# A change to a kernel

A Trainium2 kernel in raw Bass. Each change is traced through the code before it is run; then its result is given, and at the end why.

## The inputs

The reference program's inputs, by name, type and shape:

~~~text
x: float32 [16, 256, 256]
ctx_768: float32 [16, 120, 192]
L0_attn_in_proj_w: float32 [4, 768, 256]
L0_attn_in_proj_b: float32 [4, 768]
L0_attn_out_proj_w: float32 [4, 256, 256]
L0_attn_out_proj_b: float32 [4, 256]
L0_attn_ffn1_w: float32 [4, 1024, 256]
L0_attn_ffn1_b: float32 [4, 1024]
L0_attn_ffn2_w: float32 [4, 256, 1024]
L0_attn_ffn2_b: float32 [4, 256]
L0_attn_ln1_w: float32 [4, 256]
L0_attn_ln1_b: float32 [4, 256]
L0_attn_ln2_w: float32 [4, 256]
L0_attn_ln2_b: float32 [4, 256]
L0_attn_final_w: float32 [256]
L0_attn_final_b: float32 [256]
L0_xattn_Wq: float32 [256, 256]
L0_xattn_bq: float32 [256]
L0_xattn_Wk: float32 [192, 256]
L0_xattn_bk: float32 [256]
L0_xattn_Wv: float32 [192, 256]
L0_xattn_bv: float32 [256]
L0_xattn_W1: float32 [256, 512]
L0_xattn_b1: float32 [512]
L0_xattn_W2: float32 [512, 256]
L0_xattn_b2: float32 [256]
L0_ffn_W1: float32 [8, 256, 1024]
L0_ffn_b1: float32 [8, 1024]
L0_ffn_W2: float32 [8, 1024, 256]
L0_ffn_b2: float32 [8, 256]
L0_ffn_Wr: float32 [256, 8]
L0_ffn_br: float32 [8]
~~~

## The kernel

This version passes the check below. Parts that the changes do not touch are left out, as marked.

~~~python
from contextlib import ExitStack
import concourse.bass as bass
from concourse import mybir
ALU = mybir.AluOpType
ACT = mybir.ActivationFunctionType
AX = mybir.AxisListType
F32 = mybir.dt.float32
F16 = mybir.dt.float16
BF16 = mybir.dt.bfloat16
P = 128
D = 256
KD = D // P
B, T = 16, 256
N_TOK = B * T
GT = 512
NG = N_TOK // GT
TT = GT // P
GB = GT // T
L = 4
H, HD = 16, 16
F = 1024
KF = F // P
C = 4
S, E_CTX = 120, 192
# ... lines 25 to 29 left out
R_MAX = 63
class Signal:
    def __init__(self, sem, per, unit=1):
        self.sem, self.per, self.unit = sem, per, unit
    def credit(self):
        return self.per * self.unit
    def after(self, n, k=None):
        k = self.per if k is None else k
        return n * (self.per * self.unit) + (self.per + k) * self.unit
# ... lines 39 to 41 left out
    def __init__(self, sem, per, unit=1, spent=None):
        self.sem, self.start = (spent.sem, spent.after(L * NG - 1)) if spent else (sem, 0)
# ... lines 44 to 50 left out
    last = None
# ... lines 52 to 58 left out
class NormBuffers:
    def __init__(self, sb, name, gate):
# ... lines 61 to 64 left out
        self.half = sb(f"{name}_half", [P, TT], mybir.dt.int32)
# ... lines 66 to 72 left out
def norm_root(dve, buf, steps, value):
# ... lines 74 to 81 left out
    dve.tensor_scalar(buf.half[:, :], buf.var[:, :].bitcast(mybir.dt.int32), 1, None,
                      ALU.logical_shift_right).then_inc(steps, 1)
    dve.wait_ge(steps, value(k + 2))
    dve.tensor_scalar(buf.root[0][:, :].bitcast(mybir.dt.int32), buf.half[:, :], -1.0, float(0x5F3759DF),
# ... lines 86 to 108 left out
def send_high(sp, high, QS, KS, m, queries, keys, done):
    for dst, tile, width, firsts in ((QS, 2 * m, queries, (0, 2)), (KS, 2 * m + 1, keys, (0, 1))):
        for first in firsts:
            sp.dma_start(dst[first:P:4, 4 * m:4 * m + 4, 0:width], high[:, tile, 0:width]).then_inc(done.sem, 16)
def send_low(sp, low, QS, KS, m, queries, keys, done):
    for dst, tile, width, first in ((QS, 2 * m, queries, 1), (KS, 2 * m + 1, keys, 2)):
        sp.dma_start(dst[first:P:4, 4 * m:4 * m + 4, 0:width], low[:, tile, 0:width]).then_inc(done.sem, 16)
def send_maximum(sp, mrow, QS, c, done):
    sp.dma_start(QS[R_MAX:P:P // 2, 2 * c:2 * c + 2, :], mrow[c % 2][:, :]).then_inc(done.sem, 16)
class CrossStart:
# ... lines 119 to 121 left out
    def __init__(self, sb, sem, shared, dram):
        self.shared, self.dram, self.x, self.z = shared, dram, shared["x"], shared["z"]
        self.w_half = shared["w_half"]
        assert KF2 * D == KD * F2
        at, self.views = 0, {}
# ... lines 127 to 140 left out
        self.half = sb("c_half_bits", [P, n], mybir.dt.int32)
        self.root = [sb(f"c_root{i}", [P, n], F32) for i in range(2)]
        def sig(name, per, unit=1):
            return Signal(sem("c_" + name), per, unit)
        self.s_const, self.s_w_in, self.s_w_hi, self.s_w_lo, self.s_qb, self.s_zeros = (
# ... lines 146 to 149 left out
        self.zf, self.mix, self.z1 = sig("zf", TT), sig("mix", 3), sig("z1", TT)
    def load_constants(self, sp):
        sp.dma_start(self.rows[:, :], self.dram["cross_rows"].partition_broadcast(P)).then_inc(self.s_const, 16)
        sp.dma_start(self.cols[:, :], self.dram["cross_cols"]).then_inc(self.s_const, 16)
        sp.dma_start(self.ctx32[:, :, :], self.dram["ctx"][:, :, 0:GB * S]).then_inc(self.ctx_in.sem, 16)
    def load_x0(self, sp, n):
        sp.dma_start(self.x0, self.dram["x"][n * GT:(n + 1) * GT].rearrange("(t p) d -> p t d", p=P))\
          .then_inc(self.x0_in.sem, 16)
    def load_weights(self, sp, i):
        if i > 0:
            sp.wait_ge(self.s_w_in, 16 * i)
        sp.dma_start(self.w_raw[i], self.dram["cross_weights"][:, slice(*self.SPLITS[i])]).then_inc(self.s_w_in, 16)
    def load_key_rows(self, sp):
        sp.wait_ge(self.s_const, 16 * 2)
        sp.dma_start(self.shared["KS"][3:P:4, :, :], self.dram["cross_key_rows"]).then_inc(self.s_const, 16)
# ... lines 165 to 173 left out
    def query_bias(self, dve):
        dve.wait_ge(self.s_const, 16 * 2)
        dve.tensor_scalar(self.qbias[:, :], self.cols[:, 0:4:2], HD ** -0.5, None, ALU.mult).then_inc(self.s_qb, 1)
# ... lines 177 to 181 left out
    def joint_root(self, dve, n):
        stats, mean_var, var, square, slope, half, root, rooted = (
            self.stats, self.mean_var, self.var, self.square, self.slope, self.half, self.root, self.rooted)
# ... lines 185 to 194 left out
        dve.tensor_scalar(half[:, :], var[:, :].bitcast(mybir.dt.int32), 1, None, ALU.logical_shift_right)\
           .then_inc(rooted.sem, 1)
        dve.wait_ge(rooted.sem, rooted.after(n, k + 2))
        dve.tensor_scalar(root[0][:, :].bitcast(mybir.dt.int32), half[:, :], -1.0, float(0x5F3759DF),
# ... lines 199 to 222 left out
    def sum_stats(self, dve, n):
        dve.wait_ge(self.mix.sem, self.mix.after(n))
# ... lines 225 to 231 left out
    def add_first(self, pool, n, i):
# ... lines 233 to 236 left out
        pool.wait_ge(self.mix.sem, self.mix.after(n, i))
        second, op = ((self.row["fw"], ALU.mult), (self.row["fb"], ALU.add), (None, ALU.add))[i]
        second = self.x0 if second is None else second.unsqueeze(1).to_broadcast([P, TT, D])
        pool.tensor_tensor(self.z[0][:, :, :], self.z[0][:, :, :], second, op).then_inc(self.mix.sem, 1)
def decoder(nc, sb, sem, psum, shared, dram):
    x, ident, ident16, QS, KS, VS = (shared[k] for k in ("x", "ident", "ident16", "QS", "KS", "VS"))
    W, M, SC, O = psum["W"], psum["M"], psum["S"], psum["O"]
    start = shared["start"]
    END_OF = L * NG - 1
    CH = 512
# ... lines 247 to 252 left out
    at = 0
# ... lines 254 to 256 left out
        at += k * cols
    NH32 = 4
    rows = shared["spare"][:, NH32 * GT:NH32 * GT + 2 * D].rearrange("p (i n) -> p i n", i=2)
    value_cols, value_cols_in = shared["value_cols"], shared["value_cols_in"]
    cols = sb("cols", [P, 20], F32)
    AHEAD_COLS = 8
    qbias = sb("qbias", [P, 2], F32)
# ... lines 264 to 270 stand in the diff
    QK = shared["QK"]
    qk32 = shared["qk32"]
    mx, mrow, PR, OTs, On, oT = (shared[k] for k in ("mx", "mrow", "PR", "OTs", "On", "oT"))
    rden = shared["rden"]
    h32 = shared["spare"][:, 0:NH32 * GT].rearrange("p (m n) -> p m n", m=NH32)
    hT = [sb(f"hT_{h}", [P, KF, GT], F16) for h in range(2)]
    def sig(name, per, unit=1):
        return Signal(sem("d_" + name), per, unit)
    s_const, s_rows, s_x_first, s_x = sem("d_const"), sem("d_rows_in"), sem("d_x_first"), sem("d_x_in")
    s_init, s_masks = sem("d_init"), sem("d_masks")
    raw_in, w_hi, w_lo = [sig(f"raw_in{i}", NCH // NRAW, 16) for i in range(NRAW)], sig("w_hi", NCH), sig("w_lo", NCH)
    ahead_in, qb_ready, row_in, back_in = sig("ahead_in", 1, 16), sig("qb_ready", 1), \
        [sig(f"row_in{i}", 1, 16) for i in range(2)], sig("back_in", 1, 16)
    ln1_steps, z1 = sig("ln1_steps", NORM_STEPS), sig("z1", TT)
    T1_ps, xh1, xf1, xl1 = sig("T1_ps", KD), sig("xh1", KD), sig("xf1", KD), sig("xl1", KD)
    V_ps, v_f = sig("V_ps", 2), sig("v_f", 2)
    QK_ps, qk_h, qk_f, qk_l = sig("QK_ps", 4), sig("qk_h", 4), sig("qk_f", 4), sig("qk_l", 4)
    heads_in = [sig(f"heads_in{m}", 6, 16) for m in range(2)]
    ST = 3
# ... lines 290 to 295 stand in the diff
    xb1, xb2 = sig("xb1", 1), sig("xb2", 1)
    ln2_steps, z2 = sig("ln2_steps", NORM_STEPS), sig("z2", TT)
    T2_ps, xh2, xf2, xl2 = sig("T2_ps", KD), sig("xh2", KD), sig("xf2", KD), sig("xl2", KD)
    H_ps, h_f, h_h = sig("H_ps", KF), sig("h_f", KF), sig("h_h", KF)
    h_l = [sig(f"h_l{i}", KF // 2) for i in range(2)]
    Y_ps, y_x = sig("Y_ps", TT), sig("y_x", TT)
    shared["spent"] = {"H_ps": H_ps, "h_f": h_f, "h_h": h_h, "h_l": h_l[0], "Y_ps": Y_ps, "y_x": y_x, "xo": xo,
# ... lines 303 to 313 left out
    def tiles_of(ahead, front, back, tail):
        a, f, b, t = ((lambda *x, on=on: [(stage, k) for stage, *ks in x for k in ks] if on else [])
                      for on in (ahead, front, back, tail))
# ... lines 317 to 364 left out
        at = n // NG * KD + k
        return value_cols[:, at:at + 1]
    def group(g, off):
        return (g + off) % NG if isinstance(g, int) else g + off
    block_ctx = ExitStack()
    block = block_ctx.enter_context(nc.Block())
    @block.sync
    def _(sp):
        for s in (*raw_in, ahead_in, *row_in, back_in, *heads_in, *m_in, start.x0_in, start.ctx_in):
            sp.sem_inc(s.sem, s.credit())
# ... lines 375 to 381 stand in the diff
            part_from_wait(sp, shared["sp_gate"])
            sp.wait_ge(qk_h.sem, qk_h.after(n, 2 * m + 2))
            send_high(sp, QK[0], QS, KS, m, GT, GT, heads_in[m])
        def heads_low(n, m):
            sp.wait_ge(S_ps.sem, S_ps.after(n - 1, 2 * ST * (m + 1)))
            part_from_wait(sp, shared["sp_gate"])
            sp.wait_ge(qk_l.sem, qk_l.after(n, 2 * m + 2))
            send_low(sp, QK[1], QS, KS, m, GT, GT, heads_in[m])
        def maximum(n, c):
            sp.wait_ge(mrow_in.sem, mrow_in.after(n, c + 1))
            send_maximum(sp, mrow, QS, c, m_in[c % 2])
        def raw(l, chunks):
            for i in chunks:
# ... lines 395 to 399 left out
                sp.dma_start(w_raw[i % NRAW][:, :], dram["weights"][bass.ds(l, 1), :, i * CH:(i + 1) * CH]
                             .rearrange("a p n -> (a p) n")).then_inc(raw_in[i % NRAW].sem, 16)
        def columns(l, part, done):
            sp.dma_start(cols[:, part], dram["cols"][bass.ds(l, 1), :, part].rearrange("a p c -> (a p) c"))\
# ... lines 404 to 411 left out
        def row(l, i):
            last = (xb1, xb2)[i]
            sp.wait_ge(last.sem, last.after(l * NG - 1))
            part_from_wait(sp, shared["sp_gate"])
            sp.dma_start(rows[:, i, :], dram["rows"][bass.ds(l, 1), i, :].rearrange("a n -> (a n)")
# ... lines 417 to 422 left out
        def body(kind, n, g, swap, l, ahead, front, back, tail):
# ... lines 424 to 431 left out
            if kind is PRE:
                sp.dma_start(QS[3:P:4, :, :], dram["query_rows"]).then_inc(s_rows, 16)
                sp.dma_start(KS[3:P:4, :, :], dram["key_rows"]).then_inc(s_rows, 16)
                sp.dma_start(x[:, TT:, :], xd[:, TT:]).then_inc(s_x, 16)
            if front:
                maximum(n, 2)
            if ahead:
# ... lines 439 to 444 left out
            if front:
                maximum(n, 3)
            if ahead:
# ... lines 448 to 450 left out
            if ahead:
# ... lines 452 to 460 left out
            if kind is TAIL:
# ... lines 462 to 464 left out
                sp.wait_ge(xb1.sem, xb1.after(END_OF))
                sp.wait_ge(xb2.sem, xb2.after(END_OF))
                start.load_weights(sp, 1)
            if kind is END:
                sp.wait_ge(start.mix.sem, start.mix.after(0))
                start.load_x0(sp, 1)
                for s in h_l:
# ... lines 472 to 475 left out
    def _(pe):
        for s in (T1_ps, V_ps, QK_ps, M_ps, MT_ps, S_ps, O_ps, OS_ps, OT_ps, OP_ps, T2_ps, H_ps, Y_ps):
            pe.sem_inc(s.sem, s.credit())
        pe.wait_ge(s_const, 16 * 2)
# ... lines 480 to 502 left out
        def diagonals(bank_pair, r, s, first, half):
            blocks = bank_pair[:, r * GT:(r + 1) * GT]
            if s < 2:
                at = first + half * HALF
                return blocks.rearrange("p (i k) -> p i k", i=2)[:, :, at:at + HALF]
            return blocks.rearrange("p (x k) -> p x k", x=4)[:, :, half * HALF:(half + 1) * HALF]
        def unit_columns(r, s):
            times = 2 if s < 2 else 4
            return ident_b[64 * r:64 * r + HALF, :].unsqueeze(1).to_broadcast([HALF, times, HALF])
        def row_scores(n, c, s):
            if c % 2 == 0 and s == 0:
                pe.wait_ge(heads_in[c // 2].sem, heads_in[c // 2].after(n))
            pe.wait_ge(mx_in.sem, mx_in.after(n, ST * c + s))
            for i, b in ((0, s), (1, s)) if s < 2 else ((0, 0), (0, 1), (1, 0), (1, 1)):
                q, keys, at = (b * T + P, T, i * T) if s < 2 else (b * T, P, i * T + b * P)
                for r in range(2):
                    pe.matmul(M[:, r * GT + at:r * GT + at + keys], QS[64 * r:64 * r + R_MAX, 2 * c + i, q:q + P],
                              KS[64 * r:64 * r + R_MAX, 2 * c + i, b * T:b * T + keys], start=at == 0, stop=False)
            for half in range(2):
                for r in range(2):
                    last = pe.matmul(diagonals(M, r, s, P, half), mask_q[64 * r:64 * r + HALF, half, :],
                                     unit_columns(r, s), start=False, stop=half == 1)
            last.then_inc(M_ps.sem, 1)
        def key_scores(n, c, s):
            if s == 0:
                pe.wait_ge(m_in[c % 2].sem, m_in[c % 2].after(n, c // 2 + 1))
            pe.wait_ge(p_in.sem, p_in.after(n, ST * c + s))
# ... lines 530 to 541 stand in the diff
            pe.wait_ge(mx_in.sem, mx_in.after(n, ST * (c + 1)))
            pe.matmul(bank[0:C * TT, 0:P], mx[c % 2].rearrange("p h t -> p (h t)"), ident16[:, :], start=True, stop=True)\
              .then_inc(MT_ps.sem, 1)
# ... lines 545 to 551 stand in the diff
                for u in range(C):
                    at = (u % 2) * GT + (u // 2) * T
                    pe.matmul(O[32 * u:32 * u + 32, b * T:(b + 1) * T], VS[:, 2 * b, C * c + u, :],
                              probs[:, b, at:at + T], start=True, stop=False)
                for u in range(C):
                    at = (u % 2) * GT + (u // 2) * T + b * P
                    last = pe.matmul(O[32 * u:32 * u + 32, b * T + P:(b + 1) * T], VS[:, 2 * b + 1, C * c + u, :],
                                     probs[:, 2, at:at + P], start=False, stop=True)
            last.then_inc(O_ps.sem, 1)
        def turn_outputs(kind, n, t):
# ... lines 562 to 564 left out
            for c in range(C):
# ... lines 566 to 581 left out
        def shrunk(kind, n, t):
            bank = free_tile(pe, kind, n, "Y", t)
            if t == 0:
                pe.wait_ge(h_h.sem, h_h.after(n - 2))
                for s in h_l:
# ... lines 587 to 589 left out
        def body(kind, n, g, swap, l, ahead, front, back, tail):
            if kind is PRE:
                pe.wait_ge(s_rows, 16 * 2)
                pe.wait_ge(s_masks, 1)
            if kind is HEAD:
                pe.wait_ge(s_init, 1)
            if front:
# ... lines 597 to 602 left out
            if front:
# ... lines 604 to 607 left out
            if front:
# ... lines 609 to 613 left out
            if ahead:
                pe.wait_ge(z1.sem, z1.after(n + 1))
                turn(kind, n, "T1", 0, T1_ps, z[0])
            if front:
# ... lines 618 to 623 left out
            if front:
                row_scores(n, 3, 0)
                key_scores(n, 1, 0)
            if ahead:
# ... lines 628 to 632 left out
            if front:
# ... lines 634 to 639 left out
            if ahead:
# ... lines 641 to 644 left out
            if front:
                key_scores(n, 1, 2)
                row_scores(n, 3, 2)
            if ahead:
# ... lines 649 to 651 left out
            if front:
# ... lines 653 to 661 left out
            if ahead:
                row_scores(n + 1, 0, 0)
            if front:
# ... lines 665 to 667 left out
            if ahead:
                queries_keys(kind, n, 3)
            if front:
                key_scores(n, 3, 0)
            if ahead:
# ... lines 673 to 675 left out
            if front:
                key_scores(n, 3, 1)
            if ahead:
                row_scores(n + 1, 0, 2)
            if front:
                attend(n, 2)
                key_scores(n, 3, 2)
            if ahead:
# ... lines 684 to 689 left out
            if ahead:
# ... lines 691 to 694 left out
            if ahead:
# ... lines 696 to 702 left out
            if ahead:
                turn_maxima(kind, n, n + 1, 1)
            if front:
# ... lines 706 to 710 left out
    def _(act):
        for s in (w_hi, xf1, xh1, v_f, qk_f, qk_h, mrow_in, p_in, o_in, oh, xf2, xh2, h_f, h_h):
# ... lines 713 to 736 left out
        def query_key(kind, n, m, out, done):
# ... lines 738 to 740 left out
            act.activation(out, tile(kind, "QK", m)[:, :], ACT.Identity, bias=bias,
                           scale=(HD ** -0.5 if query else 1.0) / WS).then_inc(done.sem, 1)
        def query_key_high(kind, n, m):
            if m == 0:
                act.wait_ge(heads_in[0].sem, heads_in[0].after(n - 1))
                act.wait_ge(heads_in[1].sem, heads_in[1].after(n - 1))
                act.wait_ge(qk_l.sem, qk_l.after(n - 1))
            query_key(kind, n, m, QK[0][:, m, :], qk_h)
        def query_key_full(kind, n, m):
            act.wait_ge(qk_l.sem, qk_l.after(n, m - 1))
            query_key(kind, n, m, qk32[:, m % 2, :], qk_f)
        def values(kind, n, k):
# ... lines 753 to 755 left out
            act.activation(VS[:, 2 * k:2 * k + 2, :, 0:HD],
# ... lines 757 to 779 left out
        def max_row(kind, n, c):
            act.wait_ge(MT_ps.sem, MT_ps.after(n, c + 1))
            act.wait_ge(m_in[c % 2].sem, m_in[c % 2].after(n, c // 2))
            act.activation(mrow[c % 2][:, :], tile(kind, "MT", c)[0:C * TT, 0:P], ACT.Copy).then_inc(mrow_in.sem, 1)
# ... lines 784 to 789 left out
        def gelu(kind, n, m):
            act.wait_ge(H_ps.sem, H_ps.after(n - 1, m + 1))
            if m >= NH32:
                act.wait_ge(h_l[0].sem, h_l[0].after(n - 1, m - NH32 + 1))
            else:
                act.wait_ge(h_l[1].sem, h_l[1].after(n - 2, m + 1))
            act.activation(h32[:, m % NH32, :], tile(kind, "H", m)[:, :], ACT.Gelu,
                           bias=cols[:, COL["f1b"] + m:COL["f1b"] + m + 1], scale=1.0 / WS).then_inc(h_f.sem, 1)
        def exps(n, c, s):
            if s == 0:
                act.wait_ge(O_ps.sem, O_ps.after(n, c - 1))
            act.wait_ge(S_ps.sem, S_ps.after(n, ST * c + s + 1))
            act.activation(PR[c % 2][:, s, :], SC[:, :], ACT.Exp).then_inc(p_in.sem, 1)
# ... lines 803 to 807 left out
        def body(kind, n, g, swap, l, ahead, front, back, tail):
            if kind is HEAD:
                act.wait_ge(s_init, 1)
            if front:
# ... lines 812 to 821 left out
            if ahead:
# ... lines 823 to 825 left out
            if front:
# ... lines 827 to 829 left out
            if ahead:
                norm1_high(kind, n + 1, 0)
            if front:
                exps(n, 1, 0)
            if ahead:
                norm1(kind, n + 1, 1)
                norm1_high(kind, n + 1, 1)
            if front:
# ... lines 838 to 840 left out
            if ahead:
# ... lines 842 to 848 left out
            if front:
                exps(n, 1, 2)
            if ahead:
# ... lines 852 to 854 left out
            if front:
# ... lines 856 to 863 left out
            if front:
# ... lines 865 to 868 left out
            if front:
                exps(n, 3, 0)
            if ahead:
# ... lines 872 to 874 left out
            if ahead:
                query_key_high(kind, n + 1, 3)
            if front:
# ... lines 878 to 891 left out
            if ahead:
# ... lines 893 to 901 left out
            if ahead:
# ... lines 903 to 905 left out
            if front:
# ... lines 907 to 917 left out
    def _(dve):
        for s in (w_lo, qb_ready, ln1_steps, z1, xl1, mx_in, rd_in, on_in, ol, xo, ln2_steps, z2, xl2, y_x, h_l[1],
# ... lines 920 to 928 left out
        def hidden_low(n, m):
# ... lines 930 to 933 left out
            dve.tensor_tensor(hT[1][:, m, :], h32[:, m % NH32, :], hT[0][:, m, :], ALU.subtract)\
               .then_inc(h_l[1].sem, 1)
        def query_bias(l):
            dve.wait_ge(ahead_in.sem, ahead_in.after(l))
            dve.tensor_scalar(qbias[:, :], cols[:, 0:4:2], HD ** -0.5, None, ALU.mult).then_inc(qb_ready.sem, 1)
# ... lines 939 to 947 left out
        def outputs(kind, n, t):
# ... lines 949 to 952 left out
            dve.reciprocal(rden[:, t, :], bank[:, :, HD]).then_inc(rd_in.sem, 1)
            dve.wait_ge(rd_in.sem, rd_in.after(n - 1, t + 1))
            dve.tensor_tensor(On[:, t, :].rearrange("p (h d) -> p h d", h=H), bank[:, :, 0:HD],
                              rden[:, t, :].unsqueeze(2).to_broadcast([P, H, HD]), ALU.mult)\
               .then_inc(on_in.sem, 1)
        def attended(kind, n, g, k):
            if k == 0:
                dve.wait_ge(xb1.sem, xb1.after(n - 1))
# ... lines 961 to 963 left out
        def shrunk(kind, n, g, t):
            if t == 0:
                dve.wait_ge(xb2.sem, xb2.after(n - 2))
# ... lines 967 to 985 left out
        def maxima(n, c, s):
            dve.wait_ge(M_ps.sem, M_ps.after(n, ST * c + s + 1))
            if s == 0:
                dve.wait_ge(MT_ps.sem, MT_ps.after(n, c - 1))
            if s < 2:
                out, src = mx[c % 2][:, :, 2 * s + 1], M[:, :].rearrange("p (h k) -> p h k", h=C)
            else:
                out = mx[c % 2][:, :, 0:TT:2]
                src = M[:, :].rearrange("p (h b k) -> p h b k", h=C, b=GB)
            dve.tensor_reduce(out, src, AX.X, ALU.max, negate=True).then_inc(mx_in.sem, 1)
        def body(kind, n, g, swap, l, ahead, front, back, tail):
            if kind is PRE:
                dve.wait_ge(s_x_first, 16)
                norm1(0, 0)
                dve.memset(VS[:, :, :, :], 1.0).then_inc(s_init, 1)
                dve.wait_ge(s_const, 16 * 2)
# ... lines 1002 to 1009 stand in the diff
                maxima(n, 2, 0)
            if back:
                outputs(kind, n, 0)
                outputs(kind, n, 1)
                outputs(kind, n, 2)
                outputs(kind, n, 3)
            if swap == 1:
                weights(l, "qkv")
            if front:
# ... lines 1019 to 1021 left out
            if front:
# ... lines 1023 to 1025 left out
            if ahead:
# ... lines 1027 to 1031 left out
            if front:
                maxima(n, 3, 0)
            if ahead:
# ... lines 1035 to 1038 left out
            if front:
# ... lines 1040 to 1042 left out
            if front:
# ... lines 1044 to 1055 left out
            if ahead:
# ... lines 1057 to 1059 left out
            if ahead:
# ... lines 1061 to 1063 left out
            if ahead:
# ... lines 1065 to 1069 left out
            if ahead:
# ... lines 1071 to 1093 left out
            if kind is TAIL:
                start.first_scaled(dve, 1)
                start.query_bias(dve)
                start.weights_low(dve, 0)
            if kind is END:
                start.weights_low(dve, 1)
        all_bodies(dve, body)
# ... lines 1101 to 1108 stand in the diff
            if m == 0:
                pool.wait_ge(heads_in[0].sem, heads_in[0].after(n - 1))
                pool.wait_ge(heads_in[1].sem, heads_in[1].after(n - 1))
            pool.tensor_tensor(QK[1][:, m, :], qk32[:, m % 2, :], QK[0][:, m, :], ALU.subtract).then_inc(qk_l.sem, 1)
        def hidden_low(n, m):
            pool.wait_ge(h_h.sem, h_h.after(n - 1, m + 1))
            pool.wait_ge(h_f.sem, h_f.after(n - 1, m + 1))
            if m == 0:
                pool.wait_ge(Y_ps.sem, Y_ps.after(n - 2))
            pool.tensor_tensor(hT[1][:, m, :], h32[:, m % NH32, :], hT[0][:, m, :], ALU.subtract).then_inc(h_l[0].sem, 1)
        def add_row(g, row, done):
            for t in range(TT):
                last = pool.tensor_tensor(x[:, bass.ds(g * TT + t, 1), :], x[:, bass.ds(g * TT + t, 1), :],
# ... lines 1122 to 1131 stand in the diff
                pool.wait_ge(z2.sem, z2.after(n - 1))
                add_row(group(g, -1), 1, xb2)
            if front:
                if swap == 2:
# ... lines 1136 to 1143 stand in the diff
                hidden_low(n, 2)
                hidden_low(n, 3)
            if kind is LAST:
                pool.wait_ge(start.s_const, 16 * 2)
                for i in range(3):
                    start.add_first(pool, 0, i)
            if kind is TAIL:
# ... lines 1151 to 1154 left out
def cross(nc, sb, sem, psum, shared, dram):
    x, ident, ident16, QS, KS, VS = (shared[k] for k in ("x", "ident", "ident16", "QS", "KS", "VS"))
    W, M, SC, O = psum["W"], psum["M"], psum["S"], psum["O"]
    QK, qk32, mx, mrow, PR, OTs, On, oT, rden = (
        shared[k] for k in ("QK", "qk32", "mx", "mrow", "PR", "OTs", "On", "oT", "rden"))
    weight, weight_ws = shared["expert_weight"], shared["expert_weight_ws"]
    xT_f32 = dram["xT_f32"]
# ... lines 1162 to 1176 left out
    def sig(name, per, unit=1):
        return Signal(sem("c_" + name), per, unit)
    s_const, s_w_in, s_w_hi, s_w_lo, s_qb = start.s_const, start.s_w_in, start.s_w_hi, start.s_w_lo, start.s_qb
    x0_in, ctx_in = start.x0_in, start.ctx_in
    zf, mix, z1, z1b = start.zf, start.mix, start.z1, sig("z1b", 1)
# ... lines 1182 to 1185 left out
    QK_ps, qk_f, qk_h, qk_l = sig("QK_ps", 4), sig("qk_f", 4), sig("qk_h", 4), sig("qk_l", 4)
    heads_in = [sig(f"heads_in{m}", 6, 16) for m in range(2)]
    CH = GB
    CS = 4 * S
    M_ps, mx_in = sig("M_ps", CH * C), sig("mx_in", CH * C)
    MT_ps, mrow_in = sig("MT_ps", C), sig("mrow_in", C)
    m_in = [sig(f"m_in{i}", C // 2, 16) for i in range(2)]
    S_ps, p_in, O_ps, o_in = sig("S_ps", CH * C), sig("p_in", CH * C), sig("O_ps", C), sig("o_in", C)
    OS_ps, rd_in, on_in = sig("OS_ps", TT), sig("rd_in", TT), sig("on_in", TT)
    OT_ps, oh, ol = sig("OT_ps", KD), sig("oh", KD), sig("ol", KD)
    H_ps, h_f, h_h, h_l = sig("H_ps", KF2), sig("h_f", KF2), sig("h_h", KF2), sig("h_l", KF2)
# ... lines 1197 to 1225 left out
        before = AT[stage, n, k] - R
# ... lines 1227 to 1234 left out
    def _(sp):
        for s in (*heads_in, *m_in, xT_out):
            sp.sem_inc(s.sem, s.credit())
        def load_x0(n):
            if n > 1:
                sp.wait_ge(mix.sem, mix.after(n - 1))
                sp.dma_start(x0[:, :, :], dram["x"][n * GT:(n + 1) * GT].rearrange("(t p) d -> p t d", p=P))\
                  .then_inc(x0_in.sem, 16)
        def load_context(n):
            if n > 0:
                sp.wait_ge(ctx_h.sem, ctx_h.after(n - 1))
                sp.wait_ge(ctx_l.sem, ctx_l.after(n - 1))
                sp.dma_start(ctx32[:, :, :], dram["ctx"][:, :, n * (GB * S):(n + 1) * (GB * S)])\
                  .then_inc(ctx_in.sem, 16)
        def heads_high(n, m):
# ... lines 1250 to 1252 left out
            send_high(sp, QK[0], QS, KS, m, GT, GB * S, heads_in[m])
        def heads_low(n, m):
            sp.wait_ge(S_ps.sem, S_ps.after(n - 1, 2 * CH * (m + 1)))
            part_from_wait(sp, shared["sp_gate"])
            sp.wait_ge(qk_l.sem, qk_l.after(n, 2 * m + 2))
            send_low(sp, QK[1], QS, KS, m, GT, GB * S, heads_in[m])
        def maximum(n, c):
            sp.wait_ge(mrow_in.sem, mrow_in.after(n, c + 1))
            send_maximum(sp, mrow, QS, c, m_in[c % 2])
# ... lines 1262 to 1267 left out
        def first_expert(i):
            sp.wait_ge(O_ps.sem, O_ps.after(NG - 1, C - 1 + i))
            sp.dma_start(expert_raw(shared, i), dram["expert_weights"][0, :, i * KD * F:(i + 1) * KD * F])\
# ... lines 1271 to 1298 left out
    def _(pe):
        for s in (T1_ps, V_ps, QK_ps, M_ps, MT_ps, S_ps, O_ps, OS_ps, OT_ps, H_ps, Y_ps, T2_ps, R_ps):
            pe.sem_inc(s.sem, s.credit())
        pe.wait_ge(s_const, 16 * 3)
# ... lines 1303 to 1320 left out
        def row_scores(n, c, b):
# ... lines 1322 to 1324 left out
            for q in range(2):
                for i in range(2):
                    for r in range(2):
                        at = r * GT + (2 * i + q) * S
                        last = pe.matmul(M[:, at:at + S],
                                         QS[64 * r:64 * r + R_MAX, 2 * c + i, b * T + q * P:b * T + (q + 1) * P],
                                         KS[64 * r:64 * r + R_MAX, 2 * c + i, b * S:(b + 1) * S], start=True, stop=True)
            last.then_inc(M_ps.sem, 1)
        def turn_maxima(n, c):
            bank = free_tile(pe, "MT", n, c)
            pe.wait_ge(mx_in.sem, mx_in.after(n, CH * (c + 1)))
            pe.matmul(bank[0:C * TT, 0:P], mx[c % 2].rearrange("p h t -> p (h t)"), ident16[:, :], start=True, stop=True)\
              .then_inc(MT_ps.sem, 1)
        def key_scores(n, c, b):
            if b == 0:
                pe.wait_ge(m_in[c % 2].sem, m_in[c % 2].after(n, c // 2 + 1))
            pe.wait_ge(p_in.sem, p_in.after(n, CH * c + b))
            for i in range(2):
                for r in range(2):
                    at = r * GT + i * T
                    last = pe.matmul(SC[0:S, at:at + T], KS[64 * r:64 * r + R_MAX + 1, 2 * c + i, b * S:(b + 1) * S],
                                     QS[64 * r:64 * r + R_MAX + 1, 2 * c + i, b * T:(b + 1) * T], start=True, stop=True)
            last.then_inc(S_ps.sem, 1)
        def attend(n, c):
            if c == 0:
                pe.wait_ge(v_f.sem, v_f.after(n))
            pe.wait_ge(p_in.sem, p_in.after(n, CH * (c + 1)))
            pe.wait_ge(o_in.sem, o_in.after(n, c))
            for b in range(GB):
                for u in range(C):
                    at = (u % 2) * GT + (u // 2) * T
                    last = pe.matmul(O[32 * u:32 * u + 32, b * T:(b + 1) * T], VS[0:S, 2 * (n % 2) + b, C * c + u, :],
                                     PR[c % 2][0:S, b, at:at + T], start=True, stop=True)
# ... lines 1358 to 1375 left out
        def turn_outputs(n, t):
# ... lines 1377 to 1379 left out
            for c in range(C):
# ... lines 1381 to 1389 left out
        def outputs(n, k):
# ... lines 1391 to 1394 left out
            if k == 0:
                pe.wait_ge(h_h.sem, h_h.after(n))
                pe.wait_ge(h_l.sem, h_l.after(n))
# ... lines 1398 to 1489 left out
    def _(act):
        for s in (ctx_h, xh1, v_f, qk_f, qk_h, mrow_in, p_in, o_in, oh, h_f, h_h, xh2, xf2, powers):
            act.sem_inc(s.sem, s.credit())
        act.wait_ge(s_const, 16 * 3)
# ... lines 1494 to 1504 left out
        def query_key(n, m, out, done):
# ... lines 1506 to 1508 left out
            act.activation(out[:, m % 2 if out is qk32 else m, 0:width], work("QK", n, m)[:, 0:width], ACT.Identity,
                           bias=qbias[:, m // 2:m // 2 + 1] if query else cols[:, m:m + 1],
                           scale=(HD ** -0.5 if query else 1.0) / WS).then_inc(done.sem, 1)
        def query_key_full(n, m):
            act.wait_ge(qk_l.sem, qk_l.after(n, m - 1))
# ... lines 1514 to 1518 left out
        def values(n, b):
            act.wait_ge(O_ps.sem, O_ps.after(n - 2))
            act.wait_ge(V_ps.sem, V_ps.after(n))
            act.activation(VS[0:S, 2 * (n % 2) + b, :, 0:HD],
                           work("V", n, 0)[0:S, b * D:(b + 1) * D].rearrange("p (h d) -> p h d", h=H),
                           ACT.Copy, scale=1.0 / WS).then_inc(v_f.sem, 1)
        def max_row(n, c):
            act.wait_ge(MT_ps.sem, MT_ps.after(n, c + 1))
            act.wait_ge(m_in[c % 2].sem, m_in[c % 2].after(n, c // 2))
            act.activation(mrow[c % 2][:, :], work("MT", n, c)[0:C * TT, 0:P], ACT.Copy).then_inc(mrow_in.sem, 1)
        def exps(n, c, b):
# ... lines 1530 to 1532 left out
            act.activation(PR[c % 2][0:S, b, :], SC[0:S, :], ACT.Exp).then_inc(p_in.sem, 1)
# ... lines 1534 to 1543 left out
        def hidden_full(n, m):
            act.wait_ge(H_ps.sem, H_ps.after(n, m + 1))
            act.wait_ge(h_l.sem, h_l.after(n - 1, m + 1))
            act.activation(h32[:, m, :], work("H", n, m)[:, :], ACT.Relu,
                           bias=cols[:, 4 + m:5 + m], scale=1.0 / WS).then_inc(h_f.sem, 1)
        def hidden_high(n, m):
            act.wait_ge(H_ps.sem, H_ps.after(n, m + 1))
            if m == 0:
                act.wait_ge(Y_ps.sem, Y_ps.after(n - 1))
                act.wait_ge(h_l.sem, h_l.after(n - 1))
# ... lines 1554 to 1675 left out
    def _(dve):
        for s in (xl1, mx_in, rd_in, on_in, ol, y_in, z2, xl2, route):
            dve.sem_inc(s.sem, s.credit())
        dve.wait_ge(s_const, 16 * 3)
# ... lines 1680 to 1694 left out
        def outputs(n, t):
# ... lines 1696 to 1699 left out
            dve.reciprocal(rden[:, t, :], bank[:, :, HD]).then_inc(rd_in.sem, 1)
# ... lines 1701 to 1838 left out
    def _(pool):
        for s in (ctx_l, qk_l, h_l, z1b):
            pool.sem_inc(s.sem, s.credit())
        pool.wait_ge(s_const, 16 * 3)
# ... lines 1843 to 1850 left out
        def hidden_low(n, m):
# ... lines 1852 to 1855 left out
            pool.tensor_tensor(hT[1][:, m, :], h32[:, m, :], hT[0][:, m, :], ALU.subtract).then_inc(h_l.sem, 1)
# ... lines 1857 to 1870 left out
        def query_key_low(n, m):
# ... lines 1872 to 1876 left out
            pool.tensor_tensor(QK[1][:, m, 0:width], qk32[:, m % 2, 0:width], QK[0][:, m, 0:width],
                               ALU.subtract).then_inc(qk_l.sem, 1)
# ... lines 1879 to 1937 left out
    at = shared["spare"][:, :].bitcast(F16)[:, h * PRODUCTS * GT:(h + 1) * PRODUCTS * GT]
    return at.rearrange("p (i n) -> p i n", i=PRODUCTS)
def expert_half(shared, h):
    at = (shared["QS"], shared["KS"])[h].rearrange("p j n -> p (j n)")[:, 0:PRODUCTS * QUARTER]
    return at.rearrange("p (i n) -> p i n", i=PRODUCTS)
def experts(nc, sb, sem, banks, shared, dram, out):
# ... lines 1944 to 1954 left out
    B = pair_blocks(shared)
# ... lines 1956 to 1979 left out
    h_f, h_h, h_l = (count(name, 4, of=name) for name in ("h_f", "h_h", "h_l"))
# ... lines 1981 to 2001 left out
    def _(sp):
        sp.dma_start(b1[:, :, :], dram["expert_b1"]).then_inc(s_b1, 16)
        def load_bias(e):
            wait(sp, bias_x, (e - 2) * NP + NP - 1)
            sp.dma_start(b2[e % 2][:, 0, :], dram["expert_b2"][e * D:(e + 1) * D].partition_broadcast(P))\
              .then_inc(b2_in[e % 2].sem, 16)
        def load_first(e):
# ... lines 2009 to 2012 left out
            sp.dma_start(expert_raw(shared, 0), dram["expert_weights"][e, :, 0:KD * F]).then_inc(raw_in[0].sem, 16)
        def load_second(e):
# ... lines 2015 to 2018 left out
            sp.dma_start(expert_raw(shared, 1), dram["expert_weights"][e, :, KD * F:]).then_inc(raw_in[1].sem, 16)
        def load_pair(p):
            for s in x_lo:
                wait(sp, s, p - 2)
            sp.dma_start(stage[:, :, :], dram["xT_f32"][:, :, p * 2 * GT:(p + 1) * 2 * GT]).then_inc(stage_in.sem, 16)
# ... lines 2024 to 2043 left out
    def _(pe):
# ... lines 2045 to 2064 left out
        def outputs(r, u):
# ... lines 2066 to 2076 left out
            if u % TT == 0:
                wait(pe, h_l, r, 3 if u == 0 else 4)
# ... lines 2079 to 2162 left out
    def _(dve):
# ... lines 2164 to 2185 left out
        def add(r, n):
# ... lines 2187 to 2193 left out
            if n in (1, 5, 4, 3):
                wait(dve, h_l, r - 2, {1: 1, 5: 2, 4: 3, 3: 4}[n])
# ... lines 2196 to 2316 left out
    def _(pool):
# ... lines 2318 to 2343 left out
        def low(r, j):
# ... lines 2345 to 2347 left out
            pool.tensor_tensor(hT[r % 2][1][:, f, part], h32[r % 2][:, j, :], hT[r % 2][0][:, f, part], ALU.subtract)\
                .then_inc(h_l.sem, 1)
# ... lines 2350 to 2362 left out
def build(nc, dram, out):
    with ExitStack() as ctx:
        def sem(name):
            return ctx.enter_context(nc.semaphore(name))
        def sb(name, shape, dt):
            return ctx.enter_context(nc.sbuf_tensor(name, shape, dt))
        M, SC = (ctx.enter_context(nc.psum_tensor(name, [P, 2 * GT], F32)) for name in ("maxima_pair", "scores_pair"))
        rest = [ctx.enter_context(nc.psum_tensor(f"bank{i}", [P, GT], F32)) for i in range(4)]
        psum = {"W": rest[0:3], "M": M, "S": SC, "O": rest[3]}
        banks = [M[:, 0:GT], M[:, GT:], SC[:, 0:GT], SC[:, GT:], *(bank[:, :] for bank in rest)]
# ... lines 2373 to 2378 left out
        shared["QS"], shared["KS"] = (sb(name, [P, H // 2, GT], F16) for name in ("QS", "KS"))
        shared["VS16"] = sb("VS", [P, 2 * TT * H * 2 * HD], F16)
# ... lines 2381 to 2383 left out
        shared["PR"] = [sb(f"PR{i}", [P, 3, 2 * GT], F32) for i in range(2)]
        dram = {**dram, "xT_f32": nc.dram_tensor("xT_f32", (P, KD, N_TOK), F32, kind="Internal").ap()}
        with ExitStack() as att:
            def sa(name, shape, dt):
                return att.enter_context(nc.sbuf_tensor(name, shape, dt))
            shared["QK"] = [sa(f"QK{h}", [P, 4, GT], F16) for h in range(2)]
            shared["qk32"] = sa("qk32", [P, 2, GT], F32)
            shared["mx"] = [sa(f"mx{i}", [P, C, TT], F16) for i in range(2)]
            shared["mrow"] = [sa(f"mrow{i}", [C * TT, P], F16) for i in range(2)]
            shared["OTs"] = sa("OTs", [P, C, GT], F32)
# ... lines 2394 to 2401 left out
            shared["start"] = CrossStart(sa, sem, shared, dram)
            with ExitStack() as own:
                decoder(nc, lambda *a: own.enter_context(nc.sbuf_tensor(*a)), sem, psum, shared, dram)
            with ExitStack() as own:
                cross(nc, lambda *a: own.enter_context(nc.sbuf_tensor(*a)), sem, psum, shared, dram)
        with ExitStack() as own:
            experts(nc, lambda *a: own.enter_context(nc.sbuf_tensor(*a)), sem, banks, shared, dram, out)
def constants():
    import numpy as np
    slopes = (2.0 ** (-0.5)) ** np.arange(1, H + 1)
    alibi = (slopes.astype(np.float32)[:, None] * (np.arange(GT) % T)[None]).astype(np.float32)
# ... lines 2413 to 2425 stand in the diff
        "ident": np.eye(P, dtype=np.float32), "masks": masks,
        **{name: a.reshape(2 * HD, H // 2, GT) for name, a in extra.items()},
    }
def laid_out(inputs):
    import numpy as np
    f = {k.replace("L0_", ""): np.asarray(v) for k, v in inputs.items()}
    def stationary(w):
        return w.reshape(-1, P, w.shape[1]).transpose(1, 0, 2).reshape(P, -1)
    def columns(b):
        return b.reshape(-1, P).T
    order = np.concatenate([(i * H + 8 * m + r + 2 * np.arange(4)[None]) * HD + np.arange(HD)[:, None]
                            for m in range(2) for i in range(2) for r in range(2)]).ravel()
    weights = np.stack([np.concatenate([
        stationary(f["attn_in_proj_w"][l][np.append(order, np.arange(2 * D, 3 * D))].T),
        stationary(f["attn_out_proj_w"][l].T),
        stationary(f["attn_ffn1_w"][l].T), stationary(f["attn_ffn2_w"][l].T)], 1) for l in range(L)])
    cols = np.stack([np.concatenate([
        columns(f["attn_in_proj_b"][l][order]), columns(f["attn_ln1_w"][l]), columns(f["attn_ln1_b"][l]),
        columns(f["attn_ln2_w"][l]), columns(f["attn_ln2_b"][l]), columns(f["attn_ffn1_b"][l])], 1) for l in range(L)])
    rows = np.stack([f["attn_out_proj_b"], f["attn_ffn2_b"]], 1)
    value_cols = np.concatenate([*(columns(b[2 * D:]) for b in f["attn_in_proj_b"]), columns(f["xattn_bv"])], 1)
    wide = [(0, D - E_CTX), (0, 0)]
    heads = order.reshape(4, P)
    cross_weights = np.concatenate([
        stationary(f["xattn_Wq"][:, heads[0::2].ravel() % D]),
        stationary(np.pad(f["xattn_Wk"], wide)[:, heads[1::2].ravel() % D]),
        stationary(np.pad(f["xattn_Wv"], wide)), stationary(f["xattn_W1"]), stationary(f["xattn_W2"]),
        stationary(f["ffn_Wr"])], 1)
    both = np.concatenate([f["xattn_bq"], f["xattn_bk"]])
    cross_cols = np.concatenate([columns(both[order]), columns(f["xattn_b1"])], 1)
    cross_rows = np.concatenate([f[k] for k in ("attn_final_w", "attn_final_b", "xattn_b2", "ffn_br")])
    ctx = np.pad(f["ctx_768"].reshape(B * S, E_CTX).T, wide).reshape(KD, P, B * S).transpose(1, 0, 2)
    expert_weights = np.stack([np.concatenate([stationary(f["ffn_W1"][e]), stationary(f["ffn_W2"][e])], 1)
# ... lines 2459 to 2464 left out
def kernel(**inputs):
    import numpy as np
# ... lines 2467 to 2469 left out
    arrays, dram = {}, {}
    for name, a in {**laid_out(inputs), **constants()}.items():
        a = np.ascontiguousarray(a)
        arrays[f"in_{name}"] = a
        dram[name] = nc.dram_tensor(f"in_{name}", a.shape, mybir.dt.from_np(a.dtype), kind="ExternalInput").ap()
    out = nc.dram_tensor("out", (B, T, D), F32, kind="ExternalOutput").ap()
    build(nc, dram, out)
    r = run_bass_kernel_spmd(nc, [arrays], core_ids=[0])
    return r.results[0]["out"]
~~~

## The check

Each version is built for the chip and then run in the instruction-level simulator with its race detector on. The run must end, and the outputs must be finite and agree with the reference within bounds. A version can fail by a data race, a semaphore race, a deadlock, NaN or inf, wrong values, a read of memory that it has not written, or a refusal by the build. The simulator fills memory that was never written with NaN and refuses most reads of bytes that still belong to an earlier tile.

## Change 1, to the kernel above

~~~diff
--- before.py
+++ after.py
@@ -264,7 +264,6 @@
     COL = {"qkb": 0, "ln1w": 4, "ln1b": 6, "ln2w": 8, "ln2b": 10, "f1b": 12}
     HALF = P // 2
     mask_q = sb("mask_q", [P, 2, P], BF16)
-    mask_k = sb("mask_k", [P, 2, P], BF16)
     ident_b = sb("ident_b", [P, HALF], BF16)
     z, xT32, xT = (shared[k] for k in ("z", "xT32", "xT"))
     norm_buf = [NormBuffers(sb, f"norm{i + 1}", shared["dve_gate"]) for i in range(2)]
@@ -290,6 +289,7 @@
     M_ps, mx_in = sig("M_ps", ST * C), sig("mx_in", ST * C)
     MT_ps, mrow_in, m_in = sig("MT_ps", C), sig("mrow_in", C), [sig(f"m_in{i}", C // 2, 16) for i in range(2)]
     S_ps, p_in, O_ps, o_in = sig("S_ps", ST * C), sig("p_in", ST * C), sig("O_ps", C), sig("o_in", C)
+    past = sig("past", ST * C)
     OS_ps, rd_in, on_in = sig("OS_ps", TT), sig("rd_in", TT), sig("on_in", TT)
     OT_ps, oh, ol = sig("OT_ps", KD), sig("oh", KD), sig("ol", KD)
     OP_ps, xo = sig("OP_ps", 2), sig("xo", 2)
@@ -375,7 +375,7 @@
         xd = dram["x"].rearrange("(n p) d -> p n d", p=P)
         sp.dma_start(x[:, 0:TT, :], xd[:, 0:TT]).then_inc(s_x_first, 16)
         sp.dma_start(ident[:, :], dram["ident"]).then_inc(s_const, 16)
-        sp.dma_start(z[1].rearrange("p t d -> p (t d)")[:, 0:4 * P + HALF], dram["masks"]).then_inc(s_const, 16)
+        sp.dma_start(z[1].rearrange("p t d -> p (t d)")[:, 0:2 * P + HALF], dram["masks"]).then_inc(s_const, 16)
         sp.dma_start(value_cols[:, :], dram["value_cols"]).then_inc(value_cols_in, 16)
         def heads_high(n, m):
             sp.wait_ge(S_ps.sem, S_ps.after(n - 1, 2 * ST * (m + 1)))
@@ -530,12 +530,9 @@
             for i, b in ((0, s), (1, s)) if s < 2 else ((0, 0), (0, 1), (1, 0), (1, 1)):
                 k, queries, at = (b * T, T, i * T) if s < 2 else (b * T + P, P, i * T + b * P)
                 for r in range(2):
-                    pe.matmul(SC[:, r * GT + at:r * GT + at + queries], KS[64 * r:64 * r + R_MAX + 1, 2 * c + i, k:k + P],
-                              QS[64 * r:64 * r + R_MAX + 1, 2 * c + i, k:k + queries], start=at == 0, stop=False)
-            for half in range(2):
-                for r in range(2):
-                    last = pe.matmul(diagonals(SC, r, s, 0, half), mask_k[64 * r:64 * r + HALF, half, :],
-                                     unit_columns(r, s), start=False, stop=half == 1)
+                    last = pe.matmul(SC[:, r * GT + at:r * GT + at + queries],
+                                     KS[64 * r:64 * r + R_MAX + 1, 2 * c + i, k:k + P],
+                                     QS[64 * r:64 * r + R_MAX + 1, 2 * c + i, k:k + queries], start=True, stop=True)
             last.then_inc(S_ps.sem, 1)
         def turn_maxima(kind, body_n, n, c):
             bank = free_tile(pe, kind, body_n, "MT", c)
@@ -545,7 +542,7 @@
         def attend(n, c):
             if c == 0:
                 pe.wait_ge(v_f.sem, v_f.after(n))
-            pe.wait_ge(p_in.sem, p_in.after(n, ST * (c + 1)))
+            pe.wait_ge(past.sem, past.after(n, ST * (c + 1)))
             pe.wait_ge(o_in.sem, o_in.after(n, c))
             probs = PR[c % 2]
             for b in range(GB):
@@ -1002,8 +999,7 @@
                 flat = z[1].rearrange("p t d -> p (t d)")
                 dve.tensor_copy(ident16[:, :], ident[:, :])
                 dve.tensor_copy(mask_q[:, :, :], flat[:, 0:2 * P].rearrange("p (a k) -> p a k", a=2))
-                dve.tensor_copy(mask_k[:, :, :], flat[:, 2 * P:4 * P].rearrange("p (a k) -> p a k", a=2))
-                dve.tensor_copy(ident_b[:, :], flat[:, 4 * P:4 * P + HALF]).then_inc(s_masks, 1)
+                dve.tensor_copy(ident_b[:, :], flat[:, 2 * P:2 * P + HALF]).then_inc(s_masks, 1)
             if swap == 1:
                 query_bias(l)
             if front:
@@ -1101,8 +1097,15 @@
         dve.wait_ge(y_x.sem, y_x.after(L * NG - 1))
     @block.gpsimd
     def _(pool):
-        for s in (qk_l, h_l[0], xb1, xb2, start.mix):
+        for s in (past, qk_l, h_l[0], xb1, xb2, start.mix):
             pool.sem_inc(s.sem, s.credit())
+        nothing = pool.to_reg(0.0)
+        def past_only(n, c, s):
+            pool.wait_ge(p_in.sem, p_in.after(n, ST * c + s + 1))
+            x = 4 if s < 2 else 8
+            blocks = PR[c % 2][:, s, :].rearrange("p (x q) -> p x q", x=x)[:, :, 0:P]
+            pool.affine_select(blocks, blocks, [[0, x], [1, P]], base=0, channel_multiplier=-1, compare_op=ALU.is_ge,
+                               fill=nothing).then_inc(past.sem, 1)
         def query_key_low(n, m):
             pool.wait_ge(qk_h.sem, qk_h.after(n, m + 1))
             pool.wait_ge(qk_f.sem, qk_f.after(n, m + 1))
@@ -1122,10 +1125,21 @@
                                           rows[:, row, :].unsqueeze(1), ALU.add)
             last.then_inc(done.sem, 1)
         def body(kind, n, g, swap, l, ahead, front, back, tail):
+            if front:
+                for s in range(ST):
+                    past_only(n, 0, s)
+                past_only(n, 1, 0)
+                past_only(n, 1, 1)
             if ahead:
                 query_key_low(n + 1, 0)
                 query_key_low(n + 1, 1)
+            if front:
+                past_only(n, 1, 2)
+            if ahead:
                 query_key_low(n + 1, 2)
+            if front:
+                for s in range(ST):
+                    past_only(n, 2, s)
             if back:
                 if swap == 3:
                     pool.wait_ge(row_in[1].sem, row_in[1].after(l))
@@ -1136,8 +1150,12 @@
                     pool.wait_ge(row_in[0].sem, row_in[0].after(l))
                 pool.wait_ge(z1.sem, z1.after(n))
                 add_row(g, 0, xb1)
+                past_only(n, 3, 0)
             if ahead:
                 query_key_low(n + 1, 3)
+            if front:
+                past_only(n, 3, 1)
+                past_only(n, 3, 2)
             if back:
                 hidden_low(n, 0)
                 hidden_low(n, 1)
@@ -2413,13 +2431,16 @@
     high = alibi.astype(np.float16)
     low = (alibi - high.astype(np.float32)).astype(np.float16)
     i, at = np.arange(P)[:, None] % (P // 2), np.arange(P)[None]
-    masks = [at < i, at < i + P // 2, at > i, at > i + P // 2]
+    masks = [at < i, at < i + P // 2]
     masks = np.concatenate([np.where(m, np.float32(-1e38), np.float32(0)) for m in masks]
                            + [(i == at[:, :P // 2]).astype(np.float32)], 1)
     query_rows, key_rows, cross_key_rows = (np.zeros((2, HD, H // 2, GT), np.float16) for _ in range(3))
     query_rows[:, 0:2] = 1
     for r in range(2):
         key_rows[r, 0], key_rows[r, 1] = high[r::2], low[r::2]
+    for i in range(1, HD - 2):
+        at = np.arange(GT) % T
+        query_rows[:, 1 + i], key_rows[:, 1 + i] = at < T * i // (HD - 2), np.where(at >= T * i // (HD - 2), -65504, 0)
     key_rows[:, HD - 1] = cross_key_rows[:, HD - 1] = 1
     extra = {"query_rows": query_rows, "key_rows": key_rows, "cross_key_rows": cross_key_rows}
     return {
~~~

### Trace

**Step 1, the hunks.**
- `mask_k` ([P, 2, P] BF16, 512 bytes per partition) leaves SBUF.
- `past = sig("past", ST * C)` adds one semaphore, per = 12.
- The mask DMA into `z[1]` shrinks from 4·128+64 to 2·128+64 columns.
- `key_scores` loses its mask matmuls and gives every matmul into `SC` `start=True, stop=True`.
- `attend` waits on `past` in place of `p_in`.
- DVE drops the `mask_k` copy; `ident_b` now comes from column 2P.
- Pool gains the `past` credit, a register `nothing`, and `past_only`, an in-place `affine_select` on `PR`.
- Two hunks place twelve `past_only` calls in the Pool body.
- `constants` keeps two masks and fills extra query and key rows 2 to 14.

**Step 2, mask constants.** `masks` has two [128,128] parts plus a [128,64] unit part: 320 columns. The DMA takes `0:2 * P + HALF` = 320. `mask_q` reads 0:256 and `ident_b` reads 256:320. The kept pair is `at < i`, `at < i + P // 2`, with i the key and `at` the query, so queries before the key get -1e38, which is what `row_scores` needs. The new loop rebinds `i` and `at` only after `masks` is built. No printed reader of `mask_k` remains.

**Step 3, extra rows.** `range(1, HD - 2)` is 1..13, giving rows 2..14. Rows 0 and 1 keep ALiBi; row 15 keeps the maximum. Row d of pair half r lands on partition 64r+4d+3, so d=14 is partition 59, inside `0:R_MAX`, and d=15 is 63, outside it for the row pass. Thresholds 256·i//14 are 18, 36, 54, 73, 91, 109, 128, 146, 164, 182, 201, 219, 237. A term is -65504 only if q < threshold <= k. For an allowed pair k <= q this is impossible, so allowed scores are unchanged. -65504 is finite in F16, and thirteen terms reach only -851552 in fp32.

**Step 4, does exp overflow before the zeroing?** Without bins, k-q can be 127 in the diagonal block; slope 0.707 gives about 90, above fp32's exp limit near 88.7. With the bins, an unsuppressed future key is at most 18 ahead (the widest bin is 19), so ALiBi adds at most about 12.7 beyond the query's own position. Content would have to add some 75 more over the causal maximum. Suppressed ones exponentiate to 0. For q=0, keys 1..17 stay finite and 18 upward vanish. The maximum itself still comes from `row_scores` with `mask_q`, so it covers causal keys only. Overflow is not indicated.

**Step 5, `SC` flags.** For s=0, r=0 the matmuls write columns 0:256 then 256:512 of one bank, each with `start=True`. The Trainium skill's PSUM page says the first-matmul flag clears written-bits over the bank, not data, and harm comes when an open group accumulates later. Each group here is a single matmul. All 1024 columns are written for s<2 (4 blocks of 256) and s=2 (8 of 128). The bits left clear are never accumulated on; the next visit overwrites. `last` is still the final matmul, and TensorE matmuls complete in program order.

**Step 6, select geometry.** `SC` partitions are keys, columns queries. For s<2 the column is r·512+i·256+q, with keys 0..127; x=4 blocks of 256, slice 0:128 is the diagonal block, and queries 128..255 see all those keys. For s=2 keys and queries are both 128..255, in 8 blocks of 128; x=8 takes all. The expression is 0 - partition + q, kept when >= 0: exactly k <= q. Partition 0 keeps all; partition 127 keeps only q=127. Operands are fp32 in SBUF, which GpSimd may touch; it has no PSUM operand here. How the builder turns 0.0 into a register is not printed.

**Step 7, ordering on `PR`.** `exps(n,c,s)` increments `p_in` to n·12+12+3c+s+1; `past_only` waits for exactly that. Calls run (0,0..2), (1,0), (1,1), (1,2), (2,0..2), (3,0), (3,1), (3,2): twelve in order, matching per=12. For n=0, c=0, `attend` needs 12+3=15, reached after three selects. For c=3 it needs 24. Could ACT overwrite `PR[0]` at c=2 during a select of c=0? `exps` with s==0 waits `O_ps.after(n, 1)`, and attend(0) waits for those selects. The dropped `p_in` wait is implied, since each `past` increment follows its `p_in` wait. At the next trip, n+1, c=0 the wait is `O_ps.after(n+1, -1)`, attend(n,2), the last reader of `PR[0]`. No unordered pair appears.

**Step 8, does Pool order close a cycle?** Its first gate is past(0,*), (1,0), (1,1) before `query_key_low(n+1,0)`. ACT's `query_key_full` waits `qk_l.after(n, m - 1)`, a lag of two, so m=0 and m=1 need no new Pool work; m=2 needs one. PE reaches `row_scores(n + 1, 0, 0)` after key_scores(1,2); that row pass needs `qk_l` count 2 through `heads_low`, which lies behind past(1,1) only. Next, attend(2) needs count 9, behind `query_key_low(n+1,2)`. PE issues `queries_keys(kind, n, 3)` before attend(2), so tile 2 would be expected already issued; that line is left out.

**Step 9, the longest chain.** past(3,0) stands after both `add_row` calls, waiting `z2.after(n - 1)` and `z1.after(n)`. past(3,1) stands behind `query_key_low(n+1,3)`. So attend(3) now depends on z2 of the previous group and on query/key tile 3. PE issues tile 3 before key_scores(3,0). z2(n-1) comes from outputs of group n-1, whose DVE `outputs` stand near the body's start. The places of attend(3) and of the second norm are left out; nothing printed puts z2(n-1) behind attend(n,3). Trips without back skip the z2 wait. `past_only(n, 3, 0)` is inside `if front`, so front always makes twelve. `hidden_low` follows all twelve, so its `h_f` wait cannot block this trip's attention; past(0,0) of the next trip waits behind it, on H work of the earlier body.

**Step 10, the cross phase.** `QS` rows 2..14 now retain 0/1 values. `cross_key_rows` are zero there and overwrite all of `KS[3:P:4]`, so products stay zero. Row 15 is still 1.

**Step 11, resources.** SBUF shrinks. One more semaphore is taken; the total cannot be formed from the printed lines.

**Step 12, weighing.** No fault follows from printed lines. The riskiest new access is the in-place Pool select on `PR`, closed by `pool.wait_ge(p_in.sem, p_in.after(n, ST * c + s + 1))` before it and `pe.wait_ge(past.sem, past.after(n, ST * (c + 1)))` after it. Residual risks are a cycle through unprinted PE or DVE order, then the build. The forecast is a pass.

Verdict before the run: it passes the check (chance of passing: 77 in 100).

### Result

The version passed the check. It also gave the right result on a Trainium2 chip.

## Why change 1 passed

A near version produced NaN or inf:

~~~text
NonfiniteError: dt.float32@scores_pair_set:[[1024, 128], [1, 1024]]_acted has 4 nonfinite elements, 0.0030517578125%
~~~

From that version to this one:

~~~diff
--- before.py
+++ after.py
@@ -2439,4 +2439,7 @@
     for r in range(2):
         key_rows[r, 0], key_rows[r, 1] = high[r::2], low[r::2]
+    for i in range(1, HD - 2):
+        at = np.arange(GT) % T
+        query_rows[:, 1 + i], key_rows[:, 1 + i] = at < T * i // (HD - 2), np.where(at >= T * i // (HD - 2), -65504, 0)
     key_rows[:, HD - 1] = cross_key_rows[:, HD - 1] = 1
     extra = {"query_rows": query_rows, "key_rows": key_rows, "cross_key_rows": cross_key_rows}
~~~

The weak place is the exponential of unmasked future keys. `key_scores` no longer adds -1e38, and the maximum from `row_scores` covers causal keys only, so `ACT.Exp` sees k > q before `past_only` zeroes it. ALiBi alone then gives up to 0.707 · 127, about 89.8, while fp32 exp overflows near 88.7; content moves a score either way.

The line that keeps it finite is `query_rows[:, 1 + i], key_rows[:, 1 + i] = at < T * i // (HD - 2), np.where(at >= T * i // (HD - 2), -65504, 0)`. Each of thirteen thresholds adds -65504 where q < threshold <= k. That never happens for k <= q. A future key that escapes lies in the query's own bin, at most 18 ahead, worth about 12.7.

The near version lacks just this loop. Its message names `scores_pair`, shape 128 by 1024, `_acted`: the output of the activation over `SC`. Four nonfinite elements of 131072 are 0.00305%, which fits only the farthest future pairs of a steep head, likely; the message names no head. The deciding rule is exp's fp32 range, from arithmetic; that the checker rejects a nonfinite activation output comes from the message. `affine_select` would have replaced those elements afterwards; whether the near version gives wrong values on a chip is not shown.

Order on `PR` holds through `p_in` before the select and `past` after it.

The trace in hindsight. Step 4 decided it: it found about 90 against 88.7 without the bins and at most 18 keys, 12.7, with them, the near version's failure exactly. Steps 3, 6 and 7 recount correctly: thirteen thresholds, blocks of 256 and 128, and `past` waits of 15 to 24 for n = 0. Steps 8 and 9 rested partly on left-out PE and DVE lines; the pass settles that no cycle closes in the simulated run. It also settles step 6's doubt about the fill register and step 11's semaphore total, since the build accepted both.

To carry over. When a mask before an exponential is replaced by zeroing after it, bound the exponent of every masked element against the maximum that is really subtracted, and check that some term keeps it below fp32's exp limit.
